# A change to a kernel

A Trainium2 kernel in raw Bass. Each change is traced through the code before it is run; then its result is given, and at the end why.

## The inputs

From the reference program:

~~~python
kernel_name = 'mk_conv_preact_d4_conv_nchw384_r2_eb9fee'
~~~

The reference program's inputs, by name, type and shape:

~~~text
x: float32 [2, 192, 64, 64]
L0_conv_w_qkv: float32 [576, 192]
L0_conv_w_dw3: float32 [576, 1, 3, 3]
L0_conv_w_dw5: float32 [576, 1, 5, 5]
L0_conv_w_dw7: float32 [576, 1, 7, 7]
L0_conv_w_pconv: float32 [576, 1728]
L0_conv_w_proj: float32 [192, 192]
L0_conv_temperature: float32 [8, 1, 1]
L0_conv_attn_scales: float32 [3]
L1_conv_w_qkv: float32 [576, 192]
L2_conv_W_proj: float32 [416, 192]
L2_conv_b_proj: float32 [416]
L2_conv_A_log: float32 [192, 16]
L2_conv_D: float32 [192]
L2_conv_dt_bias: float32 [192]
L2_conv_W_out: float32 [192, 192]
L2_conv_b_out: float32 [192]
L3_conv_w: float32 [192, 1, 7, 7]
L3_conv_b: float32 [192]
~~~

## The kernel

This version passes the check below. Parts that the changes do not touch are left out, as marked.

~~~python
import concourse.bass as bass
from concourse import mybir
from contextlib import ExitStack
F32 = mybir.dt.float32
BF16 = mybir.dt.bfloat16
F16 = mybir.dt.float16
ALU = mybir.AluOpType
ACT = mybir.ActivationFunctionType
AX = mybir.AxisListType.X
B, C, H, W = 2, 192, 64, 64
HW = H * W
HC = C // 2
QKV = 3 * C
HD = 24
HH = HC // HD
EPS_GN = 1e-5
BH = 2 * B
NT = 3
KS = [3, 5, 7]
PHASES = 32
BLOCKS = 128
# ... lines 22 to 28 stand in the diff
SHIFTED = [0, 1, 2, 5, 6, 7]
BP = 8
UPB = BP // 2
NBATCH = QKV // (2 * BP)
NK = 14
NBLK = B * PHASES
N_STATE = 16
CH = 1024
POOL_STATES = [2, 5, 8, 11, 14]
VECTOR_STATES = [n for n in range(N_STATE) if n not in POOL_STATES]
class Arena:
    def __init__(self, mem, size):
        self.mem, self.size, self.at = mem, size, 0
    def take(self, *dims):
        n = 1
        for d in dims:
            n *= d
        v = self.mem[:, self.at:self.at + n]
        self.at += n
        assert self.at <= self.size, (self.at, self.size)
        if len(dims) == 2:
            v = v.rearrange("p (a b) -> p a b", a=dims[0])
        if len(dims) == 3:
            v = v.rearrange("p (a b c) -> p a b c", a=dims[0], b=dims[1])
        return v
    def take16(self, *dims, dt=BF16):
        n = 1
        for d in dims:
            n *= d
        v = self.mem[:, self.at:self.at + n // 2].bitcast(dt)
        self.at += n // 2
        assert self.at <= self.size
        if len(dims) == 2:
            v = v.rearrange("p (a b) -> p a b", a=dims[0])
        if len(dims) == 3:
            v = v.rearrange("p (a b c) -> p a b c", a=dims[0], b=dims[1])
        return v
# ... lines 66 to 69 left out
def linear(nc, out, wa, wc, o0, t, src, n0, n):
    last = None
    if t < 2:
        lo = 64 * t
        nc.tensor.matmul(out, wa[:, o0:o0 + 128], src[:, t, n0:n0 + n], start=True, stop=False)
        return nc.tensor.matmul(out, wc[lo:lo + 64, o0:o0 + 128], src[lo:lo + 64, 2, n0:n0 + n], start=False, stop=True)
    for b in range(B):
        lo = 64 * b
        nc.tensor.matmul(out[lo:lo + 64], wa[:, o0 + 128:o0 + 192], src[:, b, n0:n0 + n], start=True, stop=False)
    for b in range(B):
        lo = 64 * b
        last = nc.tensor.matmul(out[lo:lo + 64], wc[lo:lo + 64, o0 + 128:o0 + 192], src[lo:lo + 64, 2, n0:n0 + n],
                                start=False, stop=True)
    return last
def build(nc, inp, out):
    with ExitStack() as ctx:
        SIZE = 53100
        mem = ctx.enter_context(nc.sbuf_tensor("mem", [128, SIZE], F32))
        ps = ctx.enter_context(nc.psum_tensor("ps", [128, 8, 512], F32))
        n_sem = [0]
        def sem(name):
            n_sem[0] += 1
            return ctx.enter_context(nc.semaphore(f"{name}_{n_sem[0]}"))
        sem.norm_steps = [0]
        sem.product = [sem(n) for n in ("product_weights_high_part", "product_weights_low_part", "product_x_high_part",
                                        "product_x_low_part", "product_in_psum", "product_added")]
        sem.product_uses = [0, 0]
        sem.attention = [sem(n) for n in ("attn_consts", "attn_chain", "attn_square_sums", "attn_roots", "attn_k_diagonal",
                                          "attn_k_broadcast", "attn_centred", "attn_exp")]
        sem.attention_steps = [0]
        sem.norm = ([sem("norm_x_loaded") for _ in range(NT)], sem("norm_consts"), sem("norm_moments"),
                    sem("norm_vector_chain"), sem("norm_averaged"), sem("norm_rooted"), sem("norm_var_ready"),
                    [sem("norm_tile_done") for _ in range(NT)])
        def dram(name, shape):
# ... lines 104 to 110 stand in the diff
        xout = out.rearrange("b c h w -> b c (h w)")
        ar = Arena(mem, SIZE)
        ident = ar.take(128)
        gacc = ar.take(BH, 3 * HC)
        attn_w = ar.take(BH, HC)
        stats = ar.take(NT * 8, 6)
        keep = ar.at
        def fresh():
            a = Arena(mem, SIZE)
            a.at = keep
            return a
        layer0_depthwise(nc, sem, fresh(), ps, inp, xin, ident, base_d, d_dram, gacc)
        vpx = mem[:, SIZE - NT * HW:SIZE].bitcast(F16).rearrange("p (a f t c) -> p a f t c", a=2, f=PHASES, t=NT)
        early = Arena(mem, SIZE - NT * HW)
        early.at = early.size - 1400
        vt = mem[:, early.at - NT * HW:early.at].bitcast(F16).rearrange("p (a t n) -> p a t n", a=2, t=NT)
        early = (early.take(HH), early.take(2), early.take(3), early.take(HD, HD), early.take(HD), early.take(2, C),
                 early.take16(128, dt=F16))
        layer0_pointwise(nc, sem, fresh(), ps, inp, d_dram, gacc, vpx, early, ident)
        ar = fresh()
        xt = ar.take(NT, HW)
        keep = ar.at
# ... lines 133 to 135 left out
        layer3(nc, sem, fresh(), ps, inp, xt, xout, planes_d, conv_d, stats)
def group_norm(nc, sem, ar, ps, inp, layer, ident, xt, x_dram=None, dst=None, phased=None, apply=True,
# ... lines 138 to 150 left out
    before = sem.norm_steps[0]
    steps = (NT * 8 if ready_stats is None else 0) + NT + 1 + 4 + 7
    sem.norm_steps[0] = before + steps
    stats = stats if ready_stats is None else ready_stats
    dst = xt if dst is None else dst
# ... lines 156 to 159 left out
    with nc.Block() as block:
        @block.sync
        def _(sp):
            if x_dram is not None:
                for t in range(NT):
                    for p0, b, c0, n in pieces(t):
                        sp.dma_start(xt[p0:p0 + n, t, :], x_dram[b, c0:c0 + n, :]).then_inc(loaded[t], 16)
# ... lines 167 to 176 left out
        def _(dve):
# ... lines 178 to 182 left out
            for t in range(NT):
                if x_dram is not None:
                    dve.wait_ge(loaded[t], 16 * len(pieces(t)))
                for k in range(8 if ready_stats is None else 0):
                    last = nc.vector.bn_stats(stats[:, t * 8 + k, :], xt[:, t, 512 * k:512 * k + 512])
                    last.then_inc(chain, 1)
# ... lines 189 to 201 left out
            step(nc.vector.tensor_tensor(var, gst[:, :, 1], msq, ALU.subtract))
# ... lines 203 to 217 left out
            elif apply:
                nc.vector.tensor_scalar(dst[:, 0], xt[:, 0], rs[:, 0:1], nb[:, 0:1], ALU.mult, ALU.add).then_inc(normed[0], 1)
                nc.vector.tensor_scalar(dst[:, 1], xt[:, 1], rs[:, 1:2], nb[:, 1:2], ALU.mult, ALU.add).then_inc(normed[1], 1)
        @block.tensor
        def _(pe):
            pe.wait_ge(consts, 16 * (L + 2))
            pe.wait_ge(stat_done, L + 1)
            for t in range(NT):
                last = linear(nc, ps[:, t, 0:2], gm[:, 0:192], gm[:, 192:384], 0, t, mv, 0, 2)
            last.then_inc(averaged, 1)
        @block.scalar
        def _(act):
# ... lines 230 to 236 left out
            elif apply:
                nc.scalar.activation(dst[:, 2], xt[:, 2], ACT.Identity, bias=nb[:, 2:3],
                                     scale=rs[:, 2:3]).then_inc(normed[2], 1)
    return rs, nb
def layer0_depthwise(nc, sem, ar, ps, inp, xin, ident, base_d, d_dram, spare):
    xn = ar.take(NT, HW)
    at = ar.at
    raw = ar.take(NT, HW)
    group_norm(nc, sem, ar, ps, inp, 0, ident, raw, x_dram=xin, phased=xn)
    ar.at = at
    NM, NSTB, NWIN, NSTG, NTB = 5, 4, 3, 3, 3
    w = spare.rearrange("p a c -> p (a c)").rearrange("p (a c) -> p a c", a=2)
    stb = ar.take16(NSTB, 4, PITCH0, dt=F16)
    ext = ar.take16(len(SHIFTED), 4, PITCH0, dt=F16)
    win = ar.take16(NWIN, BP, PITCH0, dt=F16)
    WB = BP * YS * MD
    w32 = [ar.take(BP * TAPS0) for _ in range(NTB)]
    wh = [ar.take16(2 * WB + MD, dt=F16) for _ in range(2)]
    stg = [ar.take16(2 * BP, 4 * BLOCKS, dt=F16) for _ in range(NSTG)]
    pw = xn.rearrange("p t n -> p (t n)")[:, 0:NK * QKV].bitcast(F16).rearrange("p (a k n) -> p a k n", a=2, k=NK)
# ... lines 257 to 280 left out
    def base_steps(n):
        m, k = n // BP, n % BP
# ... lines 283 to 292 left out
    def grid(v):
        return v.rearrange("p r (h y x) -> p (r h) y x", h=4, x=8)
    def base_psum(m, g, b):
        return ps[0:width(m), (2 * (g % 3) if m == 0 else 0) + b, :]
    def dense_taps(n):
        return (w32[n % NTB].rearrange("p (c s) -> p c s", s=TAPS0)[0:64 + TAPROWS, :, 0:MD],
                [wh[n % 2][0:64 + TAPROWS, a * WB:a * WB + WB].rearrange("p (c s) -> p c s", s=YS * MD)[:, :, 2 * MD:3 * MD] for a in range(2)])
    def edge_taps(n, q):
        size, pitch = 8 * (q + 1), MD + PHASES - 8 * (q + 1)
        at = MD + 16 * (0, 1, 3)[q]
        src = w32[n % NTB].rearrange("p (c s) -> p c s", s=TAPS0)[0:64 + TAPROWS, :, at:at + 2 * size]
        dst = [wh[n % 2][0:64 + TAPROWS, a * WB + PHASES * q:a * WB + PHASES * q + WB].rearrange("p (c s) -> p c s", s=YS * MD)
               [:, :, 0:2 * pitch].rearrange("p c (o s) -> p c o s", o=2)[:, :, :, 0:size] for a in range(2)]
        return src.rearrange("p c (o s) -> p c o s", o=2), dst
# ... lines 307 to 313 left out
    with nc.Block() as block:
        @block.sync
        def _(sp):
            def load_taps(n):
                for t in range(2):
                    sp.dma_start(w32[n % NTB][64 * t:64 * t + TAPROWS], inp["wd"][TAPROWS * t:TAPROWS * (t + 1), n * BP * TAPS0:(n + 1) * BP * TAPS0]
# ... lines 320 to 336 left out
            def load_windows(n):
                slot, c0 = n % NWIN, 2 * BP * n
                for t in range(2):
                    sp.dma_start(win[64 * t:64 * t + TAPROWS, slot], base_d[:, c0 + BP * t:c0 + BP * t + BP]).then_inc(win_loaded[slot], 16)
            def store_out(n):
                sp.wait_ge(dw_lo, UPB * (n + 1))
                for k in range(3):
                    sp.dma_start(d_dram[:, QKV * k + 2 * BP * n:QKV * k + 2 * BP * (n + 1)], stg[n % NSTG][PHASES * k:PHASES * (k + 1)]
# ... lines 345 to 355 left out
            for n in range(2):
                load_windows(n)
            for n in range(NBATCH):
                if n >= 1:
                    store_out(n - 1)
                if n + 2 < NBATCH:
                    if n >= 1:
                        sp.wait_ge(dw_sum, UPB * n)
                    if (n + 2) % BP == 0:
                        wait_stored((n + 2) // BP)
                    load_windows(n + 2)
# ... lines 367 to 383 left out
        def _(pe):
            def base(m, g):
# ... lines 386 to 389 left out
                c0, x = 128 * m, slice(512 * g, 512 * g + 512)
                for b in range(B):
                    nc.tensor.matmul(base_psum(m, g, b), w[:, 0, c0:c0 + width(m)], xn[:, b, x], start=True, stop=False)
                for b in range(B):
                    p = slice(64 * b, 64 * b + 64)
                    nc.tensor.matmul(base_psum(m, g, b), w[p, 1, c0:c0 + width(m)], xn[p, 2, x], start=False, stop=True).then_inc(base_sum, 1)
            def unit(n, k):
# ... lines 397 to 399 left out
                for pair in (2 * k, 2 * k + 1):
                    for o in (1, 0, 2):
                        lo, hi = 8 * (o == 0), BLOCKS - 8 * (o == 2)
                        for i, (a, xa) in enumerate(((0, 0), (1, 0), (0, 1))):
                            for t in range(2):
                                p = slice(64 * t, 64 * t + TAPROWS)
                                x = win[p, n % NWIN, pair, 2 * BLOCKS * xa:2 * BLOCKS * xa + 2 * BLOCKS]
                                x = x.rearrange("p (b n) -> p b n", b=B)[:, :, lo + 8 * (o - 1):hi + 8 * (o - 1)]
                                out = ps[0:MD, dw_banks(u) + t, 256 * (pair % 2):256 * (pair % 2) + 256]
                                c0 = a * WB + YS * MD * pair + MD * (0, 2, 1)[o]
                                ins = nc.tensor.matmul(out.rearrange("p (b n) -> p b n", b=B)[:, :, lo:hi], wh[n % 2][p, c0:c0 + MD], x,
# ... lines 411 to 425 left out
        def _(act):
            def base(m, g):
                j = 8 * m + g
                for b in range(B):
# ... lines 430 to 433 left out
                    nc.scalar.copy(stb_part(m, g, 0, b), base_psum(m, g, b).rearrange("p (r n) -> p r n", r=4)).then_inc(base_hi, 1)
            def taps(n):
# ... lines 436 to 440 left out
                src, dst = dense_taps(n)
                nc.scalar.copy(dst[0], src).then_inc(w_hi, 1)
                for q in range(3):
                    src, dst = edge_taps(n, q)
                    nc.scalar.copy(dst[0], src).then_inc(w_hi, 1)
            def unit(n, k):
# ... lines 447 to 450 left out
                nc.scalar.copy(stg_part(n, k, 0), dw_psum(u)).then_inc(dw_hi, 1)
# ... lines 452 to 454 left out
            for n in range(NBATCH):
# ... lines 456 to 461 left out
                if n in (PW_AT + 1, PW_AT + 4):
                    h = (n - PW_AT) // 3
                    act.wait_ge(pw_in, 16 * (h + 1))
                    nc.scalar.copy(pw[:, 0, NK // 2 * h:NK // 2 * (h + 1)], pw32).then_inc(pw_hi, 1)
        @block.gpsimd
        def _(pool):
            def shift(m, g):
                if g in SHIFTED:
# ... lines 470 to 472 left out
                    src, dst = grid(stb[0:width(m), (8 * m + g) % NSTB]), grid(ext[0:width(m), SHIFTED.index(g)])
                    if g >= 5:
                        src, dst = src[:, :, :, 0:7], dst[:, :, :, 1:8]
                    else:
                        src, dst = src[:, :, :, 1:8], dst[:, :, :, 0:7]
                    nc.gpsimd.tensor_copy(dst, src).then_inc(ext_done, 1)
            def split_taps(n):
                pool.wait_ge(w_hi, NTAP * (n + 1))
                src, dst = dense_taps(n)
                nc.gpsimd.tensor_tensor(dst[1], src, dst[0], ALU.subtract).then_inc(w_lo, 1)
                for q in range(3):
                    src, dst = edge_taps(n, q)
                    nc.gpsimd.tensor_tensor(dst[1], src, dst[0], ALU.subtract).then_inc(w_lo, 1)
# ... lines 486 to 496 left out
        def _(dve):
            def base(m, g):
                for b in range(B):
                    dve.wait_ge(base_hi, 2 * (8 * m + g) + b + 1)
                    nc.vector.tensor_tensor(stb_part(m, g, 1, b), base_psum(m, g, b).rearrange("p (r n) -> p r n", r=4),
                                            stb_part(m, g, 0, b), ALU.subtract).then_inc(base_lo, 1)
            def unit(n, k):
                u = UPB * n + k
                dve.wait_ge(dw_hi, u + 1)
                nc.vector.tensor_tensor(stg_part(n, k, 1), dw_psum(u), stg_part(n, k, 0), ALU.subtract).then_inc(dw_lo, 1)
            for k in range(NTB):
                nc.vector.memset(w32[k][32:64], 0.0).then_inc(taps_cleared, 1)
            for k in range(2):
                for a in range(2):
                    nc.vector.memset(wh[k][:, a * WB:a * WB + WB + MD * a].bitcast(F32), 0.0).then_inc(taps_cleared, 1)
            for g in range(8):
                base(0, g)
            for n in range(NBATCH):
# ... lines 515 to 518 left out
                if n in (PW_AT + 2, PW_AT + 5):
                    h = (n - PW_AT) // 3
                    dve.wait_ge(pw_hi, h + 1)
                    half = slice(NK // 2 * h, NK // 2 * (h + 1))
                    nc.vector.tensor_tensor(pw[:, 1, half], pw32, pw[:, 0, half], ALU.subtract).then_inc(pw_lo, 1)
def layer0_pointwise(nc, sem, ar, ps, inp, d_dram, gacc, vpx, early, ident):
    NSLOT = 3
    pw = ar.take16(2, NK, QKV, dt=F16)
    dbuf = ar.take16(NSLOT, NK * 1024, dt=F16)
# ... lines 528 to 532 left out
    assert ar.at <= ar.size - NT * HW - 1400
    bm, temp, scl, tri, order, wp, ident16 = early
    NJ = PHASES // 2
# ... lines 536 to 540 left out
    sem.loads = [(d_loaded[k % NSLOT][k // NSLOT], 48 * ((NJ - 1 - k % NSLOT) // NSLOT + 1)) for k in range(2 * NSLOT)]
# ... lines 542 to 547 left out
    sem.wproj = sem("l0_wproj_loaded")
# ... lines 549 to 551 left out
    with nc.Block() as block:
        @block.sync
        def _(sp):
            for j in range(NJ):
                if j >= NSLOT:
                    sp.wait_ge(acc_done, 4 * (j - NSLOT + 1))
                for f in range(2):
                    src, dst = d_dram[2 * j + f], dbuf[:, j % NSLOT, :, 512 * f:512 * f + 512]
                    sp.dma_start(dst[:, 0:NK - 1], src[0:128 * (NK - 1)].rearrange("(k p) n -> p k n", p=128)).then_inc(d_loaded[j % NSLOT][f], 16)
                    for h in range(2):
                        sp.dma_start(dst[64 * h:64 * h + 64, NK - 1], src[128 * (NK - 1):3 * QKV]).then_inc(d_loaded[j % NSLOT][f], 16)
# ... lines 563 to 570 left out
        def _(pe):
            def pconv(i):
# ... lines 573 to 576 left out
                for k in range(NK):
                    for n, (a, wa) in enumerate(((0, 0), (0, 1), (1, 0))):
                        for h in range(2):
                            rows = slice(64 * h, 64 * h + 64) if k == NK - 1 else slice(0, 128)
# ... lines 581 to 584 left out
            def gram(i):
# ... lines 586 to 588 left out
                for h in range(2):
                    ins = nc.tensor.matmul(ps[0:HC, 4 + b, HC * h:HC * h + HC], x[:, h * HC:(h + 1) * HC], x[:, C + h * HC:C + (h + 1) * HC],
                                           start=(f == 0 and h == 0), stop=(f == PHASES - 1), skip_group_check=True)
# ... lines 592 to 601 left out
            for b in range(B):
                for x in range(2):
                    for h in range(2):
                        c0 = C * x + HC * h
                        ins = nc.tensor.matmul(ps[0:HC, 6, 4 * x + 2 * b + h:4 * x + 2 * b + h + 1], sqsum[:, b, c0:c0 + HC], ones,
# ... lines 607 to 609 left out
        def _(dve):
# ... lines 611 to 613 left out
            for i in range(NBLK):
# ... lines 615 to 617 left out
                nc.vector.tensor_tensor(main[:, 1], v[:, 0:128], main[:, 0], ALU.subtract)
                nc.vector.tensor_tensor(rest[:, 1], v[:, 128:C], rest[:, 0], ALU.subtract).then_inc(v_lo, 1)
# ... lines 620 to 625 left out
        def _(act):
            nc.scalar.copy(ident16, ident)
            for i in range(NBLK):
# ... lines 629 to 632 left out
                bank = 2 * (i % 2)
                nc.scalar.copy(qkv[:, i % 2, 0:HALF], ps[:, bank, 0:HALF])
                nc.scalar.copy(qkv[:, i % 2, HALF:2 * C], ps[:, bank + 1, 0:2 * C - HALF])
                main, rest = v_parts(i)
                nc.scalar.copy(main[:, 0], ps[:, bank + 1, 2 * C - HALF:2 * C - HALF + 128])
                nc.scalar.copy(rest[:, 0], ps[:, bank + 1, 2 * C - HALF + 128:HALF]).then_inc(qkv_out, 1)
            act.wait_ge(gram_sum, NBLK)
            nc.scalar.copy(gacc[0:HC, :, HC:2 * HC].rearrange("p (b h) c -> p b h c", b=B),
                           ps[0:HC, 4:6, 0:2 * HC].rearrange("p b (h c) -> p b h c", h=2))
            act.wait_ge(norm_sum, 1)
            nc.scalar.copy(gacc[0:HC, 0, 0:2 * BH], ps[0:HC, 6, 0:2 * BH])
def layer0_attention(nc, sem, ar, ps, inp, vpx, vt, early, ident, gacc, attn_w, xin, xt, stats):
# ... lines 645 to 649 left out
    with nc.Block() as block:
# ... lines 651 to 660 left out
        def _(act):
            act.wait_ge(m_sum, 1)
            nc.scalar.copy(mm.rearrange("p (b c) -> p b c", b=3), ps[:, 0:3, 0:C])
# ... lines 664 to 667 left out
    assert ar.at <= ar.size - 2 * NT * HW - 1400
def attention(nc, sem, ar, ps, inp, ident, gacc, attn_w, layer, constants, load=None, turn=None):
    at = ar.at
# ... lines 671 to 692 left out
    ar.at = at
    (consts, chain, sums, roots, diag_k, bcast, centred, exped) = sem.attention
    P_ = slice(0, HC)
    def bc(v, shape):
        return v.to_broadcast(shape)
    with nc.Block() as block:
        @block.sync
        def _(sp):
            if load is not None:
                for t in range(NT):
                    for p0, b, c0, n in pieces(t):
                        sp.dma_start(load[0][p0:p0 + n, t, :], load[1][b, c0:c0 + n, :]).then_inc(load[2], 16)
        @block.tensor
        def _(pe):
# ... lines 707 to 720 left out
            for i in range(NT, NT * PHASES // 4 if layer == 0 else NT):
                turned(i)
        @block.scalar
        def _(act):
            def out_of_psum(i):
                act.wait_ge(v_sum, i + 1)
                g, t = i // NT, i % NT
                nc.scalar.copy(vt[:, :, t, 512 * g:512 * g + 512], ps[:, 2 + 2 * t:4 + 2 * t, :]).then_inc(v_out, 1)
# ... lines 729 to 734 left out
            for i in range(3 * NT, NT * PHASES // 4 if layer == 0 else 3 * NT):
                out_of_psum(i)
        @block.vector
        def _(dve):
# ... lines 739 to 769 left out
            V.tensor_tensor(em[P_], a[P_], bc(mx[P_].unsqueeze(2), [HC, BH, HD]), ALU.subtract).then_inc(centred, 1)
# ... lines 771 to 779 left out
            for k, top in enumerate(parts):
# ... lines 781 to 789 left out
                dst = wsum if k == 0 else em
# ... lines 791 to 797 left out
def product_block(nc, sem, ar, ps, tag, src, w, ia, ic, xt, stats, x_from=None, x_to=None, x_wait=None, bias=None,
# ... lines 799 to 807 left out
    (w_hi, w_lo, x_hi, x_lo, summed, added) = sem.product
    use, splits = sem.product_uses
    sem.product_uses[0] = use + 1
    sem.product_uses[1] = splits + (parts is None)
# ... lines 812 to 815 left out
    elif x_to is not None:
        stored = sem(f"{tag}_stored")
# ... lines 818 to 822 left out
    with nc.Block() as program:
        @program.sync
        def _(sp):
            if x_from is not None:
                sp.wait_ge(x_wait[0], x_wait[1])
            for h in range(4):
                s = slice(1024 * h, 1024 * h + 1024)
                if x_from is not None:
                    if h >= 2:
                        sp.wait_ge(added, q0 + 2 * NT * (h - 1))
                    for t in range(NT):
                        for p0, b, c0, n in pieces(t):
                            sp.dma_start(xr[p0:p0 + n, h % 2, t], x_from[b, c0:c0 + n, s]).then_inc(loaded[h % 2], 16)
                elif x_to is not None:
                    sp.wait_ge(added, q0 + 2 * NT * (h + 1))
                    for t in range(NT):
                        for p0, b, c0, n in pieces(t):
                            sp.dma_start(x_to[b, c0:c0 + n, s], xt[p0:p0 + n, t, s]).then_inc(stored, 16)
        @program.tensor
        def _(pe):
# ... lines 843 to 845 left out
            for k in range(NK):
                def bank(t):
                    q = NT * k + t
                    if q >= 8:
                        pe.wait_ge(out_free, out0 + q - 7)
                    return ps[:, q % 8, :]
                if parts is None:
                    pe.wait_ge(x_hi, k0 + k + 1)
                    pe.wait_ge(x_lo, k0 + k + 1)
# ... lines 855 to 865 left out
                for n, (a, xa) in enumerate(PASSES):
                    for b in range(B):
                        nc.tensor.matmul(out[64 * b:64 * b + 64], w16[a][:, ia[b] + 128:ia[b] + C], operand(xa, b, k), start=(n == 0), stop=False)
                for n, (a, xa) in enumerate(PASSES):
                    for b in range(B):
                        p = slice(64 * b, 64 * b + 64)
                        ins = nc.tensor.matmul(out[p], w16[a][p, ic + 128:ic + C], operand(xa, 2, k)[p], start=False, stop=(n == 2))
                ins.then_inc(summed, 1)
        @program.scalar
        def _(act):
            def high(k):
                if k >= 2:
                    act.wait_ge(summed, q0 + NT * (k - 1))
                nc.scalar.copy(x16[k % 2][:, 0], src[:, :, 512 * k:512 * k + 512]).then_inc(x_hi, 1)
# ... lines 880 to 895 left out
        def _(pool):
            for k in range(NK if parts is None else 0):
                pool.wait_ge(x_hi, k0 + k + 1)
                nc.gpsimd.tensor_tensor(x16[k % 2][:, 1], src[:, :, 512 * k:512 * k + 512], x16[k % 2][:, 0], ALU.subtract).then_inc(x_lo, 1)
        @program.vector
        def _(dve):
            V = nc.vector
            dve.wait_ge(w_hi, use + 1)
            V.scalar_tensor_tensor(out=w16[1], in0=w, scalar=SCALE, in1=w16[0], op0=ALU.mult, op1=ALU.subtract).then_inc(w_lo, 1)
# ... lines 905 to 924 left out
    return (stored, 16 * 16) if x_to is not None else None
def layer1(nc, sem, ar, ps, inp, xt_, x2, ident, gacc, attn_w, stats):
    xn = ar.take(NT, HW)
    at = ar.at
    group_norm(nc, sem, ar, ps, inp, 1, ident, xt_, dst=xn, ready_stats=stats)
    ar.at = at
    SRC = [0, 2, 1]
    NB = HW // 128
# ... lines 933 to 950 left out
    with nc.Block() as block:
# ... lines 952 to 958 left out
        def _(pe):
# ... lines 960 to 978 left out
            for b in range(B):
                for rb, _, c0, n in parts(b):
                    for kb in range(2):
                        kn = 64 if kb else 128
                        ins = nc.tensor.matmul(ps[0:n, 4 + 2 * b + rb, 0:2 * C], xx[0:kn, 2 * b + kb, c0:c0 + n],
# ... lines 984 to 1002 left out
        def _(act):
            for k in range(NB):
                act.wait_ge(tsum, k + 1)
                nc.scalar.copy(xt[:, k % 2, :], ps[:, k % 2, 0:2 * C]).then_inc(tout, 1)
            act.wait_ge(xxsum, 1)
            nc.scalar.copy(xx.rearrange("p (b r) c -> p b r c", b=B)[:, :, 0, :],
                           ps[:, 2, 0:2 * C].rearrange("p (b c) -> p b c", b=B)).then_inc(xxout, 1)
            nc.scalar.copy(xx.rearrange("p (b r) c -> p b r c", b=B)[0:64, :, 1, :],
                           ps[0:64, 3, 0:2 * C].rearrange("p (b c) -> p b c", b=B)).then_inc(xxout, 1)
            act.wait_ge(tts, 1)
            nc.scalar.copy(tt.rearrange("p (b r) c -> p b r c", b=B)[:, :, 0, :],
                           ps[:, 4:8, 0:2 * C].rearrange("p (b r) c -> p b r c", b=B)[:, :, 0, :])
            nc.scalar.copy(tt.rearrange("p (b r) c -> p b r c", b=B)[0:64, :, 1, :],
                           ps[0:64, 4:8, 0:2 * C].rearrange("p (b r) c -> p b r c", b=B)[:, :, 1, :]).then_inc(tto, 1)
            act.wait_ge(gsum, 1)
            nc.scalar.copy(gacc[0:HC, :, 0:2 * HC], ps[0:HC, 0:4, 0:2 * HC])
            nc.scalar.copy(gacc[0:HC, :, 2 * HC:3 * HC], ps[0:HC, 4:8, 0:HC])
    ar.at = at + 2 * 2 * C + B * 2 * C + 2 * 2 * C + B * 2 * 2 * C + 2 * C + HH
# ... lines 1021 to 1029 left out
    with nc.Block() as block:
# ... lines 1031 to 1044 left out
        def _(act):
            act.wait_ge(a_sum, 1)
            nc.scalar.copy(awt[0:HC], ps[0:HC, 0, 0:BH * HC].rearrange("p (a c) -> p a c", a=BH)).then_inc(a_out, 1)
            act.wait_ge(m_sum, 1)
            nc.scalar.copy(ma, ps[:, 1:3, 0:C])
            for b in range(B):
                nc.scalar.copy(mc[64 * b:64 * b + 64], ps[64 * b:64 * b + 64, 3 + b, 0:C]).then_inc(m_out, 1)
    return product_block(nc, sem, ar, ps, "l1", xn, mm, (0, C), 2 * C, xt_, stats, x_to=x2)
def layer2(nc, sem, ar, ps, inp, xt, x2, x2_stored, ident, stats):
# ... lines 1054 to 1056 left out
    y = ar.take(NT, HW)
# ... lines 1058 to 1063 left out
    b3 = ar.take16(HW)
    hs = ar.take(N_STATE)
    bc_d = nc.dram_tensor("l2_bc", [B, 2 * N_STATE, HW], F32).ap()
    z = ar.take(HW)
    at = ar.at
    dx = ar.take(HW)
    ring_at = ar.at
    zs, dxs = [z, xn[:, 0], xn[:, 1]], [dx, xn[:, 2]]
    ar.at = at
    w16 = [ar.take16(2, NPR, dt=F16) for _ in range(2)]
    x16 = [ar.take16(2 * NT, 512, dt=F16).rearrange("p (s t) n -> p s t n", s=2) for _ in range(2)]
    assert ar.at <= ring_at
    ar.at = ring_at
# ... lines 1077 to 1083 left out
    ar.at = at
# ... lines 1085 to 1087 left out
    def load_weights(sp):
        sp.dma_start(stage[0:96, 0:NSEL * 128], inp["sel2"]).then_inc(sel_loaded, 16)
        for dst, src in ((wst[:, 0], inp["w2a"]), (wst[:, 1], inp["w2c"]), (woa, inp["wo2a"]), (woc, inp["wo2c"]),
                          (cols[:, 0:15], inp["cols2"]), (na, inp["alog2"]), (bias_s, inp["bcbias2"])):
            sp.dma_start(dst, src).then_inc(loaded, 16)
# ... lines 1093 to 1096 left out
    norm_at.at = at
    group_norm(nc, sem, norm_at, ps, inp, 2, ident, xt, more_sp=load_weights, more_pool=convert_selector, ready_stats=stats)
    WSCALE = 64.0
    NK2 = HW // 512
# ... lines 1101 to 1103 left out
    x_hi = sem("l2_x_high_part")
    x_lo = sem("l2_x_low_part")
# ... lines 1106 to 1129 left out
    with nc.Block() as block:
        @block.sync
        def _(sp):
            for k in range(NK2):
# ... lines 1134 to 1136 left out
                if k % 4 == 3:
                    s = slice(512 * (k - 3), 512 * (k + 1))
# ... lines 1139 to 1147 left out
        def _(pe):
# ... lines 1149 to 1158 left out
            for k in range(NK2):
                x = x16[k % 2]
                def bank(i):
                    return ps[:, (NOUT * k + i) % 8, :]
                def by_image(i, c0):
                    out = bank(i)
                    for n, (a, xa) in enumerate(PASSES):
                        for b in range(B):
                            nc.tensor.matmul(out[64 * b:64 * b + 64], w16[a][:, 0, c0:c0 + 64], x[:, xa, b], start=(n == 0), stop=False)
                    for n, (a, xa) in enumerate(PASSES):
                        for b in range(B):
                            p = slice(64 * b, 64 * b + 64)
                            ins = nc.tensor.matmul(out[p], w16[a][p, 1, c0:c0 + 64], x[p, xa, 2], start=False, stop=(n == 2))
                    ins.then_inc(summed, 1)
                def two_tiles(i, c0):
                    for t in range(2):
                        for n, (a, xa) in enumerate(PASSES):
                            nc.tensor.matmul(bank(i + t), w16[a][:, 0, c0:c0 + 128], x[:, xa, t], start=(n == 0), stop=False)
                    for n, (a, xa) in enumerate(PASSES):
                        for t in range(2):
                            p = slice(64 * t, 64 * t + 64)
                            ins = nc.tensor.matmul(bank(i + t), w16[a][p, 1, c0:c0 + 128], x[p, xa, 2], start=False, stop=(n == 2))
                            if n == 2:
                                ins.then_inc(summed, 1)
                pe.wait_ge(x_hi, k + 1)
                pe.wait_ge(x_lo, k + 1)
# ... lines 1185 to 1197 left out
        def _(act):
            def high(k):
                if k >= 2:
                    act.wait_ge(summed, NOUT * (k - 1))
                nc.scalar.copy(x16[k % 2][:, 0], xn[:, :, 512 * k:512 * k + 512]).then_inc(x_hi, 1)
            def out(k, i, dst, bias):
                act.wait_ge(summed, NOUT * k + i + 1)
                nc.scalar.activation(dst[:, 512 * k:512 * k + 512], ps[:, (NOUT * k + i) % 8, :], ACT.Identity, bias=bias, scale=1.0 / WSCALE
# ... lines 1206 to 1212 left out
            for k in range(NK2):
                for i, t in ((1, 0), (2, 1)):
                    out(k, i, y[:, t], cols[:, 5 * t:5 * t + 1])
                act.wait_ge(x_lo, k + 1)
# ... lines 1217 to 1230 left out
        def _(dve):
            V = nc.vector
            def low(k):
                if k >= 2:
                    dve.wait_ge(summed, NOUT * (k - 1))
                dve.wait_ge(x_hi, k + 1)
                V.tensor_tensor(x16[k % 2][:, 1], xn[:, :, 512 * k:512 * k + 512], x16[k % 2][:, 0], ALU.subtract).then_inc(x_lo, 1)
            def split_bc(k):
                s, f, n = slice(512 * k, 512 * k + 512), full[:, k % 2], 5 * k
# ... lines 1240 to 1245 left out
                for part in (1, 2):
                    dve.wait_ge(bcv, n + 2 * part - 1)
                    V.tensor_tensor(rest, f if part == 1 else rest, parts[:, part - 1, s], ALU.subtract).then_inc(bcv, 1)
# ... lines 1249 to 1252 left out
            V.scalar_tensor_tensor(out=w16[1], in0=wst, scalar=WSCALE, in1=w16[0], op0=ALU.mult, op1=ALU.subtract).then_inc(w_split, 1)
# ... lines 1254 to 1265 left out
    ar.at = ring_at
# ... lines 1267 to 1284 left out
    NCH = HW // CH
    pb = [ps[:, 0:2, :], ps[:, 2:4, :]]
    py = ps[:, 6:8, :]
# ... lines 1288 to 1310 left out
    with nc.Block() as block:
        @block.sync
        def _(sp):
            def spread(dst, row, t, j, done):
                for h in range(2):
                    b = t if t < 2 else h
                    sp.dma_start(dst[64 * h:64 * h + 64], bc_d[b, row, j * CH:j * CH + CH].partition_broadcast(64)).then_inc(done, 16)
# ... lines 1318 to 1361 left out
        def _(act):
            def keep_state(t, j, n):
                act.wait_ge(scan_done, count(t, j, n) + 3)
                nc.scalar.copy(hs[:, n:n + 1], hh[:, n % 4, CH - 1:CH]).then_inc(carried, 1)
# ... lines 1366 to 1370 left out
            def chunk(t, j, first=False, last=False):
                for n in range(N):
# ... lines 1373 to 1393 left out
                    if last and t + 1 < NT:
# ... lines 1395 to 1402 left out
            for t in range(NT):
# ... lines 1404 to 1410 left out
                chunk(t, NCH - 1, last=True)
# ... lines 1412 to 1427 left out
        def _(dve):
# ... lines 1429 to 1454 left out
            def chunk(t, j, first=False, last=False):
                for n in range(N):
# ... lines 1457 to 1459 left out
                    if n == 1 and first and t:
                        add_y(t, 0, halves(y[:, t - 1, HW - CH:HW]), 2 * t)
                    if n == 1 and not first:
                        add_y(t, j, halves(y[:, t, bass.ds((j - 1) * CH, CH)]), 2 * t + 1 + last)
# ... lines 1464 to 1468 left out
                    if last and t + 1 < NT:
# ... lines 1470 to 1474 left out
            for t in range(NT):
                dve.wait_ge(dx_done, 2 * t + 1)
                chunk(t, 0, first=True)
                dve.wait_ge(dx_done, 2 * t + 2)
                for j in range(1, NCH - 1):
                    chunk(t, j)
                chunk(t, NCH - 1, last=True)
            add_y(NT - 1, NCH, halves(y[:, NT - 1, HW - CH:HW]), 2 * NT)
    ar.at = at
    bo = cols[:, 0:15].rearrange("p (t k) -> p t k", t=NT)[:, :, 4]
    product_block(nc, sem, ar, ps, "l2", y, wo, (0, 0), C, xt, stats, x_from=x2, x_wait=x2_stored, bias=bo)
def layer3(nc, sem, ar, ps, inp, xt, xout, planes_d, conv_d, stats):
    norm_at = Arena(ar.mem, ar.at + 700)
    norm_at.at = ar.at
    ar.at += 700
# ... lines 1490 to 1506 stand in the diff
    NPIECE = NB3 // 3
    bias_in = sem("l3_bias_loaded")
# ... lines 1509 to 1520 stand in the diff
    conv_sum = sem("l3_sum_in_psum")
    conv_out = sem("l3_sum_in_sbuf")
    NSTG = 4
    conv_stored = [sem("l3_sum_stored") for _ in range(NSTG)]
    conv_in, conv_base = [v for v, _ in sem.loads[NW:]], [n for _, n in sem.loads[NW:]]
    biased = sem("l3_bias_added")
# ... lines 1527 to 1539 stand in the diff
        c0 = (n * BP + q) * YS * M3 + o * M3
        return wh[64 * t:64 * t + TAPROWS, a, c0:c0 + M3]
    def bank(n):
        return 2 * (n % 4)
    def load_taps(sp, i):
        sp.dma_start(w32[i % 2][0:64 + TAPROWS], inp["wd3"][:, 3 * WC * i:3 * WC * (i + 1)]).then_inc(tap_in[i % 2], 16)
# ... lines 1546 to 1551 stand in the diff
        def _(sp):
            sp.dma_start(bias, inp["b3"]).then_inc(bias_in, 16)
# ... lines 1554 to 1579 stand in the diff
            for t in range(NT):
                if t == 2:
                    for k in range(NSTG):
                        sp.wait_ge(conv_stored[k], 32 * (NB3 // NSTG))
                for p0, b, c0, n in pieces(t):
                    sp.dma_start(cv[p0:p0 + n, t], conv_d[b, c0:c0 + n]).then_inc(conv_in[t], 16)
            for t in range(NT):
                for h in range(2):
                    s = slice(HW // 2 * h, HW // 2 * (h + 1))
                    sp.wait_ge(added, 8 * t + 4 * h + 4)
                    for p0, b, c0, n in pieces(t):
                        sp.dma_start(xout[b, c0:c0 + n, s], xt[p0:p0 + n, t, s]).then_inc(out_stored, 16)
            sp.wait_ge(out_stored, 128)
# ... lines 1593 to 1602 stand in the diff
                    for o in range(YS):
                        for i, (a, xa) in enumerate(((0, 0), (1, 0), (0, 1))):
# ... lines 1605 to 1612 stand in the diff
        @block.scalar
        def _(act):
            def normalise(t):
                for r in range(4):
                    if t:
                        act.wait_ge(x_lo, 4 * t - 3 + r)
                    nc.scalar.activation(phase_rows(r).rearrange("p f (y x) -> p f y x", x=8), natural(xt[:, t], r), ACT.Identity,
                                         bias=nb[:, t:t + 1], scale=rs[:, t:t + 1]).then_inc(x_norm, 1)
# ... lines 1621 to 1634 stand in the diff
            for n in range(NB3):
                act.wait_ge(conv_sum, n + 1)
                if n >= NSTG:
                    act.wait_ge(conv_stored[n % NSTG], 32 * (n // NSTG))
                nc.scalar.copy(stg[:, n % NSTG, :].rearrange("p (t n) -> p t n", t=2), ps[:, bank(n):bank(n) + 2, :]).then_inc(conv_out, 1)
                act.wait_ge(conv_out, n + 1)
                for b in range(B):
                    dst = conv_d[b, CB * n:CB * n + CB].rearrange("(g j) (f n) -> (j f) g n", j=4, f=M3)
                    act.dma_start(dst, stg[:, n % NSTG, :].rearrange("p (g b n) -> p g b n", g=4, b=B)[:, :, b]).then_inc(conv_stored[n % NSTG], 16)
        @block.gpsimd
# ... lines 1645 to 1686 stand in the diff
                V.tensor_scalar(xt[:, t], xt[:, t], bias[:, t:t + 1], None, ALU.add).then_inc(biased, 1)
            for t in range(NT):
                dve.wait_ge(biased, t + 1)
                dve.wait_ge(conv_in[t], conv_base[t] + 16 * len(pieces(t)))
                for h in range(2):
                    for r in range(4):
                        x = natural(xt[:, t], r)[:, :, 8 * h:8 * h + 8]
                        V.tensor_tensor(x, flat(cv[:, t].rearrange("p (f r n) -> p f r n", f=8, r=4)[:, :, r])[:, :, 8 * h:8 * h + 8], x, ALU.add
                                        ).then_inc(added, 1)
def layouts(v):
    import numpy as np
    f = np.float32
    o = {"x": v["x"], "ident": np.eye(128, dtype=f)}
    def packed_rows(w):
        return w[0:128], np.concatenate([w[128:192], w[128:192]], 0)
    def packed_vec(w):
# ... lines 1703 to 1708 left out
    wd = np.zeros((2, TAPROWS, QKV // 2, TAPS0), f)
# ... lines 1710 to 1716 left out
    for n, (s, p, r) in enumerate(rows):
        for o_, q, po, ro in np.ndindex(YS, 3, 8, 4):
            dy, dx, k = 4 * (o_ - 1) + r - ro, 8 * s + p - po, KS[q] // 2
            if max(abs(dy), abs(dx)) <= k:
                for t in range(2):
                    wd[t, n, :, place[o_, q, ro] + po] = dws[q].reshape(-1, 2, BP, *dws[q].shape[1:])[:, t, :, dy + k, dx + k].reshape(-1)
    o["wd"] = wd.reshape(2 * TAPROWS, QKV // 2 * TAPS0)
# ... lines 1724 to 1751 left out
    w3 = v["L3_conv_w"][:, 0].reshape(C // (2 * BP), 2, BP, 7, 7)
    wd3 = np.zeros((64 + TAPROWS, C // (2 * BP), BP, YS, PHASES), f)
# ... lines 1754 to 1759 left out
    o["wd3"] = wd3.reshape(64 + TAPROWS, C // 2 * YS * PHASES)
    o["b3"] = packed_vec(v["L3_conv_b"])
    return o
def kernel(**inputs):
# ... lines 1764 to 1768 left out
    for name, a in layouts({k: np.asarray(a) for k, a in inputs.items()}).items():
        a = np.ascontiguousarray(a)
        arrays[f"in_{name}"] = a
        aps[name] = nc.dram_tensor(f"in_{name}", a.shape, mybir.dt.from_np(a.dtype), kind="ExternalInput").ap()
    res = nc.dram_tensor("out_0", (B, C, H, W), F32, kind="ExternalOutput").ap()
# ... lines 1774 to 1776 left out
~~~

## The check

Each version is built for the chip and then run in the instruction-level simulator with its race detector on. The run must end, and the outputs must be finite and agree with the reference within bounds. A version can fail by a data race, a semaphore race, a deadlock, NaN or inf, wrong values, a read of memory that it has not written, or a refusal by the build. The simulator fills memory that was never written with NaN and refuses most reads of bytes that still belong to an earlier tile.

## Change 1, to the kernel above

~~~diff
--- before.py
+++ after.py
@@ -22,7 +22,7 @@
 TAPROWS = 56
 YS = 3
 MD = 3 * PHASES
-PLANE = 18 * 8
+PLANE = 18 * 9 + 2
 PITCH = 4 * PLANE
 PITCH0 = 4 * BLOCKS
 TAPS0 = 2 * MD
@@ -104,7 +104,7 @@
             return nc.dram_tensor(name, shape, F32).ap()
         base_d = nc.dram_tensor("base_phases", [TAPROWS, QKV, PITCH0], F16).ap()
         d_dram = nc.dram_tensor("depthwise_out", [PHASES, 3 * QKV, 4 * BLOCKS], F16).ap()
-        planes_d = nc.dram_tensor("l3_planes", [B, C, TAPROWS, 2 * PLANE], F16).ap()
+        planes_d = nc.dram_tensor("l3_planes", [PHASES, C, B, 2 * PLANE], F16).ap()
         conv_d = dram("l3_conv", [B, C, HW])
         x2 = dram("x_after_1", [B, C, HW])
         xin = inp["x"].rearrange("b c h w -> b c (h w)")
@@ -1490,17 +1490,12 @@
     NB3, NW, CB = C // 16, 3, 16
     M3 = PHASES
     WC = BP * YS * M3
-    pl = ar.take16(2, TAPROWS * 2 * PLANE, dt=F16)
-    cv = pl.rearrange("p a n -> p (a n)").bitcast(F32)[:, 0:NT * HW].rearrange("p (t n) -> p t n", t=NT)
-    pl = pl.rearrange("p a (c r h n) -> p a c r h n", r=4, h=2, n=PLANE)
+    shared = ar.take(NT * HW)
+    cv = shared.rearrange("p (t n) -> p t n", t=NT)
+    pl = shared[:, 0:PHASES * 2 * PLANE].bitcast(F16).rearrange("p (a f r h n) -> p a f r h n", a=2, f=8, r=4, h=2)
     wh = ar.take16(2, NB3 * WC, dt=F16)
-    at = ar.at
     win = ar.take16(NW, BP, PITCH, dt=F16)
-    end = ar.at
-    ar.at = at
     w32 = [ar.take(3 * WC) for _ in range(2)]
-    ar.at = max(ar.at, end)
-    at = ar.at
     tmp = ar.take(HW)
     stg = tmp.rearrange("p (k n) -> p k n", k=4)
     bias = ar.take(NT)
@@ -1509,12 +1504,12 @@
     tap_in = [sem("l3_taps_loaded") for _ in range(2)]
     tap_hi = sem("l3_taps_high_part")
     tap_lo = sem("l3_taps_low_part")
-    zeroed = sem("l3_unused_borders_cleared")
+    zeroed = sem("l3_planes_cleared")
+    win_cleared = sem("l3_windows_cleared")
     x_norm = sem("l3_normalised")
     x_hi = sem("l3_high_part")
     x_lo = sem("l3_low_part")
     columns = sem("l3_mirrored_columns")
-    shifted = sem("l3_shifted_planes")
     rows_done = sem("l3_mirrored_rows")
     stored = [sem("l3_planes_stored") for _ in range(NT)]
     win_in, win_base = [v for v, _ in sem.loads[0:NW]], [n for _, n in sem.loads[0:NW]]
@@ -1527,13 +1522,11 @@
     added = sem("l3_added")
     out_stored = sem("l3_out_stored")
     def main_rows(t, r, a):
-        return pl[:, t % 2, 0:8, r, a, 8:136]
+        return pl[:, t % 2, :, r, a, 0:18 * 9].rearrange("p f (y x) -> p f y x", x=9)[:, :, 1:17, 1:9]
     def natural(v, r):
         return v.rearrange("p (y r x f) -> p f r y x", y=16, r=4, x=8)[:, :, r]
     def phase_rows(r):
         return tmp.rearrange("p (f r n) -> p f r n", f=8, r=4)[:, :, r]
-    def grid(v):
-        return v.rearrange("p c r h (y x) -> p (c r h) y x", x=8)[:, :, 1:17]
     def flat(v):
         return v.rearrange("p f (y x) -> p f y x", x=8)
     def taps_of(n, q, o, t, a):
@@ -1546,6 +1539,15 @@
     def first_taps(sp):
         for i in range(2):
             load_taps(sp, i)
+    def load_windows(sp, n):
+        last = BP * PITCH
+        for t in range(2):
+            c0 = CB * n + BP * t
+            src = planes_d[:, c0:c0 + BP].rearrange("f c b n -> f (c b n)")
+            dst = win[64 * t:64 * t + TAPROWS, n % NW].rearrange("f c n -> f (c n)")
+            sp.dma_start(dst[0:32], src).then_inc(win_in[n % NW], 16)
+            sp.dma_start(dst[32:44, 1:last], src[20:32, 0:last - 1]).then_inc(win_in[n % NW], 16)
+            sp.dma_start(dst[44:56, 0:last - 1], src[0:12, 1:last]).then_inc(win_in[n % NW], 16)
     rs, nb = group_norm(nc, sem, norm_at, ps, inp, 3, None, xt, apply=False, more_sp=first_taps, ready_stats=stats)
     with nc.Block() as block:
         @block.sync
@@ -1554,26 +1556,23 @@
             for t in range(NT):
                 if t < 2:
                     sp.wait_ge(tap_hi, t + 1)
-                    sp.wait_ge(tap_lo, t + 1)
+                    sp.wait_ge(tap_lo, 3 * (t + 1))
                     load_taps(sp, t + 2)
                 sp.wait_ge(rows_done, t + 1)
                 for p0, b, c0, n in pieces(t):
-                    sp.dma_start(planes_d[b, c0:c0 + n].rearrange("c f n -> c (f n)"),
-                                 pl[p0:p0 + n, t % 2].rearrange("p c r h n -> p (c r h n)")).then_inc(stored[t], 16)
-            sp.wait_ge(tap_hi, NPIECE)
-            sp.wait_ge(tap_lo, NPIECE)
-            sp.wait_ge(stored[0], 16)
-            sp.wait_ge(stored[1], 16)
-            for n in range(NB3):
-                if n >= NW:
-                    sp.wait_ge(conv_sum, n - NW + 1)
+                    sp.dma_start(planes_d[:, c0:c0 + n, b].rearrange("f c n -> c f n"),
+                                 pl[p0:p0 + n, t % 2].rearrange("p f r h n -> p (f r) (h n)")).then_inc(stored[t], 16)
+                if t == 1:
+                    sp.wait_ge(win_cleared, 1)
+                    sp.wait_ge(stored[0], 16)
+                    sp.wait_ge(stored[1], 16)
+                    for n in range(NW):
+                        load_windows(sp, n)
+            for n in range(NW, NB3):
+                sp.wait_ge(conv_sum, n - NW + 1)
                 if CB * n == 128:
                     sp.wait_ge(stored[2], 32)
-                for t in range(2):
-                    for b in range(B):
-                        c0 = CB * n + BP * t
-                        sp.dma_start(win[64 * t:64 * t + TAPROWS, n % NW, :, 2 * PLANE * b:2 * PLANE * b + 2 * PLANE],
-                                     planes_d[b, c0:c0 + BP].rearrange("c f n -> f c n")).then_inc(win_in[n % NW], 16)
+                load_windows(sp, n)
             for k in range(NSTG):
                 sp.wait_ge(conv_stored[k], 32 * (128 // CB // NSTG))
             sp.wait_ge(stored[2], 32)
@@ -1593,10 +1592,10 @@
         @block.tensor
         def _(pe):
             for n in range(NB3):
-                pe.wait_ge(win_in[n % NW], win_base[n % NW] + 64 * (n // NW + 1))
-                if n == 0:
-                    pe.wait_ge(tap_hi, NPIECE)
-                    pe.wait_ge(tap_lo, NPIECE)
+                pe.wait_ge(win_in[n % NW], win_base[n % NW] + 96 * (n // NW + 1))
+                if n % 3 == 0:
+                    pe.wait_ge(tap_hi, n // 3 + 1)
+                    pe.wait_ge(tap_lo, n + 3)
                 if n >= 4:
                     pe.wait_ge(conv_out, n - 3)
                 for h in range(2):
@@ -1605,8 +1604,8 @@
                             for j in range(4):
                                 for t in range(2):
                                     x = win[64 * t:64 * t + TAPROWS, n % NW, 4 * h + j].rearrange("p (b h n) -> p b h n", b=B, h=2)
-                                    out = ps[M3 * j:M3 * j + M3, bank(n) + t, 256 * h:256 * h + 256].rearrange("p (b n) -> p b n", b=B)
-                                    ins = nc.tensor.matmul(out, taps_of(n, 4 * h + j, o, t, a), x[:, :, xa, 8 * o:8 * o + 128],
+                                    out = ps[M3 * j:M3 * j + M3, bank(n) + t, 256 * h:256 * h + 256].rearrange("p (b y x) -> p b y x", b=B, x=8)
+                                    ins = nc.tensor.matmul(out, taps_of(n, 4 * h + j, o, t, a), x[:, :, xa, 9 * o:9 * o + 144].rearrange("p b (y x) -> p b y x", x=9)[:, :, :, 1:9],
                                                            start=(o == 0 and i == 0), stop=(o == YS - 1 and i == 2),
                                                            skip_group_check=True)
                 ins.then_inc(conv_sum, 1)
@@ -1621,14 +1620,9 @@
             def taps(i):
                 act.wait_ge(tap_in[i % 2], 16 * (i // 2 + 1))
                 nc.scalar.copy(wh[0:64 + TAPROWS, 0, 3 * WC * i:3 * WC * (i + 1)], w32[i % 2][0:64 + TAPROWS]).then_inc(tap_hi, 1)
-            def shift_right(t):
-                k = t % 2
-                act.wait_ge(x_lo, 4 * (t + 1))
-                nc.scalar.copy(grid(pl[:, k, 8:11])[:, :, :, 1:8], grid(pl[:, k, 5:8])[:, :, :, 0:7]).then_inc(shifted, 1)
             normalise(0)
             taps(0)
             for t in range(NT):
-                shift_right(t)
                 if t + 1 < NT:
                     normalise(t + 1)
                 taps(t + 1)
@@ -1645,42 +1639,45 @@
         def _(pool):
             def taps(i):
                 pool.wait_ge(tap_hi, i + 1)
-                s = slice(3 * WC * i, 3 * WC * (i + 1))
                 q = slice(0, 64 + TAPROWS)
-                nc.gpsimd.tensor_tensor(wh[q, 1, s], w32[i % 2][q], wh[q, 0, s], ALU.subtract).then_inc(tap_lo, 1)
+                for m in range(3):
+                    s = slice(WC * (3 * i + m), WC * (3 * i + m + 1))
+                    nc.gpsimd.tensor_tensor(wh[q, 1, s], w32[i % 2][q, WC * m:WC * m + WC], wh[q, 0, s], ALU.subtract).then_inc(tap_lo, 1)
+            nc.gpsimd.memset(win.rearrange("p a c n -> p (a c n)").bitcast(F32), 0.0).then_inc(win_cleared, 1)
             for i in range(NPIECE):
                 taps(i)
         @block.vector
         def _(dve):
             V = nc.vector
-            def column(k, c, x):
-                return pl[:, k, c].rearrange("p r h (y x) -> p (r h) y x", x=8)[:, :, 1:17, x]
+            def pads(t):
+                def at(f, n):
+                    return pl[:, t % 2, f, :, :, n:n + 144].rearrange("p r h (y x) -> p r h y x", x=9)[:, :, :, :, 0]
+                for i in (1, 2, 3):
+                    V.tensor_copy(at(8 - i, 9), at(i, 10)).then_inc(columns, 1)
+                for i in (0, 1, 2):
+                    V.tensor_copy(at(i, 18), at(6 - i, 17)).then_inc(columns, 1)
             def rows(t):
-                k = t % 2
-                dve.wait_ge(shifted, 2 * (t + 1))
+                p = pl[:, t % 2]
                 dve.wait_ge(columns, 6 * (t + 1))
                 for r in range(1, 4):
-                    V.tensor_copy(pl[:, k, :, r, :, 0:8], pl[:, k, :, 4 - r, :, 8:16])
+                    V.tensor_copy(p[:, 3:8, r, :, 0:9], p[:, 3:8, 4 - r, :, 9:18])
+                    V.tensor_copy(p[:, 0:3, r, :, 1:10], p[:, 0:3, 4 - r, :, 10:19])
                 for r in range(3):
-                    ins = V.tensor_copy(pl[:, k, :, r, :, 136:144], pl[:, k, :, 2 - r, :, 128:136])
+                    V.tensor_copy(p[:, 3:8, r, :, 153:162], p[:, 3:8, 2 - r, :, 144:153])
+                    ins = V.tensor_copy(p[:, 0:3, r, :, 154:163], p[:, 0:3, 2 - r, :, 145:154])
                 ins.then_inc(rows_done, 1)
-            for k in range(2):
-                V.memset(pl[:, k, :, 0, :, 0:8], 0.0).then_inc(zeroed, 1)
-                V.memset(pl[:, k, :, 3, :, 136:144], 0.0).then_inc(zeroed, 1)
+            V.memset(shared[:, 0:PHASES * 2 * PLANE], 0.0).then_inc(zeroed, 1)
+            dve.wait_ge(zeroed, 1)
             for t in range(NT):
-                k = t % 2
                 if t == 2:
                     dve.wait_ge(stored[0], 16)
                 for r in range(4):
                     dve.wait_ge(x_norm, 4 * t + r + 1)
-                    V.tensor_copy(main_rows(t, r, 0), phase_rows(r)).then_inc(x_hi, 1)
+                    V.tensor_copy(main_rows(t, r, 0), flat(phase_rows(r))).then_inc(x_hi, 1)
                     dve.wait_ge(x_hi, 4 * t + r + 1)
-                    V.tensor_tensor(main_rows(t, r, 1), phase_rows(r), main_rows(t, r, 0), ALU.subtract).then_inc(x_lo, 1)
+                    V.tensor_tensor(main_rows(t, r, 1), flat(phase_rows(r)), main_rows(t, r, 0), ALU.subtract).then_inc(x_lo, 1)
                 dve.wait_ge(x_lo, 4 * t + 4)
-                V.tensor_copy(grid(pl[:, k, 11:14])[:, :, :, 0:7], grid(pl[:, k, 0:3])[:, :, :, 1:8]).then_inc(shifted, 1)
-                for i in range(3):
-                    V.tensor_copy(column(k, 8 + i, 0), column(k, 3 - i, 0)).then_inc(columns, 1)
-                    V.tensor_copy(column(k, 11 + i, 7), column(k, 6 - i, 7)).then_inc(columns, 1)
+                pads(t)
                 rows(t)
             dve.wait_ge(bias_in, 16)
             for t in range(NT):
~~~

### Trace

1. Hunks, in order.
 - `PLANE` goes from 144 to 18·9+2 = 164, so `PITCH` = 656.
 - `planes_d` becomes [32, C, B, 328].
 - The layer 3 arena gets `shared`, which backs `cv` and `pl`. `win` and `w32` no longer overlap.
 - Semaphores: `win_cleared` is added and `shifted` removed.
 - `main_rows` gets a 9-wide grid; `grid` is removed.
 - `load_windows` is new: three DMAs per half.
 - SP: `tap_lo` counts by 3, and windows 0 to 2 are loaded inside the `t == 1` trip.
 - PE: 96 per window, taps awaited per piece, 9-wide reads.
 - ACT: `shift_right` is removed.
 - Pool: tap split in thirds, `win` memset.
 - DVE: one memset, `pads`, new `rows`.

2. Space, since the total is tight. `keep` is 128 + 1152 + 384 + 144 = 1808 floats, plus `xt` 12288 = 14096, plus 700 = 14796. Then `shared` 12288, `wh` 2·12·768/2 = 9216, `win` 3·8·656/2 = 7872, `w32` 2·2304 = 4608, `tmp` 4096, `bias` 3. The sum is 52879 floats = 211516 bytes, against `SIZE` 53100 = 212400 bytes. The assert holds by 884 bytes.

3. Plane shapes. `shared[:, 0:PHASES * 2 * PLANE]` is 10496 floats = 20992 halves = 2·8·4·2·164, so the rearrange fits. `main_rows` takes 162 = 18·9, then rows 1:17 and columns 1:9, giving [p, 8, 16, 8]. `flat(phase_rows(r))` has the same shape. Three free dims fit the DVE's 3-D pattern for a two-input op.

4. Are the mirrored columns right? Pixel −1 is phase 7, position −1, and mirrors pixel 1, phase 1, position 0. `at(8 - i, 9)` from `at(i, 10)` with i=1 is phase 7, column 0, from phase 1, column 1. Pixel 64 mirrors 62: `at(0, 18)` from `at(6, 17)`. The largest slice is 18:162, inside 164. Both sides agree.

5. Mirrored rows: r=3 takes row 1 of phase 1 (pixel −1 from pixel 1). At the bottom r=0 takes row 16 of phase 2 (64 from 62). For f in 0:3 the ranges are 1:10 from 10:19 and 154:163 from 145:154, carrying the right pad at 18 and 153. Sources and destinations are disjoint, and `dve.wait_ge(columns, 6 * (t + 1))` covers the pads. Cells never mirrored hold zero from the memset, ordered by `dve.wait_ge(zeroed, 1)`.

6. Windows. `src` is 32 rows of 8·656 = 5248. Rows 32:44 take phases 20:32 (f 5 to 7) one element later; rows 44:56 take phases 0:12 one element earlier. PE reads indices 1 to 161 of each plane: a right-shifted row reads source 0 to 160, a left-shifted one 2 to 162. No read crosses a plane. The two edge cells left by the shift, 0 and 5247, hold the Pool memset's zeros, awaited by `sp.wait_ge(win_cleared, 1)`.

7. Counts. Six DMAs per batch make 96, which matches `96 * (n // NW + 1)`. A slot is reloaded only after `conv_sum` n−2, so batch n−3 has been consumed and its 96 had landed. `tap_lo` is 3 per piece: PE at n=0, 3, 9 waits 3, 6, 12, and `tap_hi` 1, 2, 4. SP waits 3 and 6 before reloading `w32[0]` and `w32[1]`. All match.

8. Can SP block? At t=1 it waits `rows_done` 2, `win_cleared`, and stores 0 and 1. Pool clears `win` first, and no one needs window loads before `rows_done` 2. Batch 8 waits `stored[2]` at 32, already issued. No cycle appears.

9. Matmul operand: x is [56, b 2, y 16, x 8] with strides 328, 9, 1, and the output is 256 contiguous columns. The shapes match.

10. `cv` over `pl`: SP waits `conv_stored` at 64 each and `stored[2]` at 32 before filling `cv`, and stores 0 and 1 were awaited at t=1. Closed.

11. The removed `shift_right` carried `act.wait_ge(x_lo, 4 * (t + 1))`; for t=2 that was x_lo ≥ 12. `stg = tmp.rearrange("p (k n) -> p k n", k=4)` shares `tmp` with `phase_rows`. So what now keeps ACT's `stg` writes behind DVE's last reads of `tmp`?

12. Following ACT: `normalise(2)` waits `x_lo` 5 to 8, writes `tmp` and raises `x_norm` to 12. `taps(2)` and `taps(3)` wait only `tap_in`. Then n=0 waits `conv_sum` 1 and copies into `stg[:, 0]` = `tmp[:, 0:1024]`, which is f 0 and 1 of all four r.

13. Does `conv_sum` 1 imply `x_lo` 12? PE at n=0 waits `win_in[0]`, `tap_hi` 1 and `tap_lo` 3. `win_in[0]` comes from `load_windows(sp, 0)`, now issued in the `t == 1` trip after `rows_done` 2 and `stored[0]`, `stored[1]`. Those reach only DVE's work through `rows(1)`. The load of tap piece 3 is issued earlier still, before `rows_done` 2. The old order put every window load behind `rows_done` 3; that edge went with the move.

14. DVE at t=2 passes `stored[0]` and then reads `phase_rows(r)` twice per r, in `tensor_copy` and `tensor_tensor`. With r=3 it reads `tmp` at f 0 and 1, inside `stg` slot 0. No wait on ACT, PE or SP before the n=0 copy names a value produced by these reads (`x_lo` 9 to 12, `columns` 18 or `rows_done` 3). The Trainium skill's big-picture page says engines run in parallel and synchronize only through semaphores. The pair is an unordered write after read. Batches 1 and 2 add the same on slots 1 and 2, since their windows are also loaded early.

15. Could timing hide it? The store and window DMAs before `conv_sum` 1 are long and DVE's eight ops likely finish first, so the values may well come out right. A detector that goes by ordering still sees the pair.

16. Weighing. Layout, mirrors, counts and space all close. An open fault is ACT's `stg` copy at n=0 against DVE's t=2 reads of `tmp`, unordered on every schedule though perhaps not overlapping in time. The forecast is a reported data race; a pass remains possible only if the detector goes by overlap.

Verdict before the run: it fails with a data race (chance of passing: 14 in 100).

### Result

The version failed with a data race.

~~~text
RaceCondition: Single-core race (core 0)
WRITE(mem) without proper synchronization with prior op READ(mem) which is DVE instruction #1273, but this WRITE is only synchronized with DVE instructions through #1271.
Prior Instruction I-24616 : DVE TensorTensor wait:S[l3_high_part_140]>=9 out=[dt.float16@mem_set+29766:[[106200, 128], [1312, 8], [9, 16], [1, 8]]] in=[dt.float32@mem_set+48780:[[53100, 128], [512, 8], [1, 128]], dt.float16@mem_set+29602:[[106200, 128], [1312, 8], [9, 16], [1, 8]]] op=AluOpType.subtract  update:S[l3_low_part_141]++1
Current Instruction I-24450 : ACT TensorCopy wait:S[l3_sum_in_psum_147]>=1 out=[dt.float32@mem_set+48780:[[53100, 128], [1, 1024]]] in=[dt.float32@ps_set:[[4096, 128], [1, 1024]]]  update:S[l3_sum_in_sbuf_148]++1
~~~

## Trying a fix

Steps 11 to 14 found it. DVE's TensorTensor #1273, waiting `l3_high_part` 9 (t=2, r=0), reads `tmp` from 48780. ACT's n=0 `stg` copy writes 1024 floats there, ordered only through #1271. ACT must await `x_lo` 12 before any `stg` write.

~~~diff
--- before.py
+++ after.py
@@ -1627,4 +1627,5 @@
                     normalise(t + 1)
                 taps(t + 1)
+            act.wait_ge(x_lo, 4 * NT)
             for n in range(NB3):
                 act.wait_ge(conv_sum, n + 1)
~~~

DVE raises `x_lo` to 12 with its last read of `tmp`, after the `tensor_copy` reads too, so the one wait covers all four `stg` slots and keeps the early window loads. No deadlock should follow: ACT has already issued `normalise(2)` and all taps, and DVE's t=2 work needs only those and `stored[0]`. Counts and space stay as they are. The remaining risk is a second fault that the first race hid. Chance of passing: 87 in 100.

The patched version passed the check.

The run confirms that `act.wait_ge(x_lo, 4 * NT)` closes the reported pair and uncovers no second fault; the patched version was not run on a chip. It cures the fault. The early window loads stay, and what goes is only the overlap of `stg` copies with DVE's last `tmp` reads. The cause's "ACT must await" is too strong: holding SP's window loads for `rows_done` 3 would also order the copies, but would give up the early loads.

## Why change 1 failed

The rule is that engines are ordered only by semaphores. It comes from the Trainium skill's big-picture page, which calls unsynced access to the same memory a real hazard.

Before the change, `shift_right(2)` protected these lines directly, and SP's wait for the last mirrored rows protected them through the window loads.

A chip is exposed too: an early copy would put convolution sums into the planes that DVE splits. Whether timing ever lets it happen was not run.

The trace in hindsight. The forecast was right. Step 11 decided it by listing the wait that left with `shift_right` and the `tmp`/`stg` overlap. Steps 12 to 14, which traced the missing edge to the moved window loads, hold.

The message also confirms step 2's sum as far as `tmp`, which starts at 48780, where the listed sizes put it. The total of 52879 floats, the 884 bytes spare and the 96 per window stand on a recount.

Step 15 rested on a timing guess, which the message does not test. The message does settle step 16's doubt about the detector, since what it reports is a missing order. Step 14's further claim for slots 1 and 2 was not reported, but the patched version closes it with the same line, because ACT waits once before the whole loop.

To carry over. When a change deletes an instruction along with its wait, or moves loads earlier, check every scratch buffer that a later stage reuses. Trace whether the first new writer still waits, directly or through other engines, on the old contents' last reader.
